# A change to a kernel

A Trainium2 kernel in Tile for eight cores. Each change is traced through the code before it is run; then its result is given, and at the end why.

## The inputs

From the reference program:

~~~python
kernel_name = 'mk_seq_postln_d1_jaxref_r4_1978d0'
~~~

The reference program's inputs, by name, type and shape, before any split over the cores:

~~~text
L0_attn_x: bfloat16 [4, 1024, 256]
L0_attn_Wq: bfloat16 [256, 256]
L0_attn_Wk: bfloat16 [256, 256]
L0_attn_Wv: bfloat16 [256, 256]
L0_attn_Wfc: bfloat16 [256, 256]
L0_ffn_router_weight: bfloat16 [32, 256]
L0_ffn_router_bias: bfloat16 [32]
L0_ffn_gate_w: bfloat16 [32, 128, 256]
L0_ffn_up_w: bfloat16 [32, 128, 256]
L0_ffn_down_w: bfloat16 [32, 256, 128]
L0_ffn_shared_gate_w: bfloat16 [256, 256]
L0_ffn_shared_up_w: bfloat16 [256, 256]
L0_ffn_shared_down_w: bfloat16 [256, 256]
~~~

## The kernel

This version passes the check below.

~~~python
import concourse.bass as bass
from concourse import mybir
from concourse.masks import make_identity
BF = mybir.dt.bfloat16
F32 = mybir.dt.float32
F16 = mybir.dt.float16
I32 = mybir.dt.int32
AF = mybir.ActivationFunctionType
OP = mybir.AluOpType
AX = mybir.AxisListType
def input_shard_spec():
    return {"L0_attn_x": (("core_a", "core_b"), "hbm", None)}
def layernorm(nc, sm, h, out, mag, tag):
    st = sm.tile([128, 4, 6], F32, name="st" + tag)
    mv = sm.tile([128, 4, 2], F32, name="mv" + tag)
    for j in range(4):
        nc.vector.bn_stats(out=st[:, j, :], in_=h(j))
    for j in range(4):
        nc.vector.bn_aggr(out=mv[:, j, :], in_=st[:, j, :])
    ve = sm.tile([128, 4], F32, name="ve" + tag)
    nc.vector.tensor_scalar(out=ve[:], in0=mv[:, :, 1], scalar1=1e-5, scalar2=None, op0=OP.add)
    rs = sm.tile([128, 4], F32, name="rs" + tag)
    nc.gpsimd.tensor_tensor(out=rs[:], in0=ve[:], in1=mag[:], op=OP.pow)
    nm = sm.tile([128, 4], F32, name="nm" + tag)
    nc.vector.scalar_tensor_tensor(out=nm[:], in0=mv[:, :, 0], scalar=-1.0, in1=rs[:], op0=OP.mult, op1=OP.mult)
    for j in range(4):
        if j % 2:
            nc.vector.tensor_scalar(out=out[:, j, :], in0=h(j), scalar1=mv[:, j, 0:1], scalar2=rs[:, j:j + 1],
                                    op0=OP.subtract, op1=OP.mult)
        else:
            nc.scalar.activation(out[:, j, :], h(j), AF.Identity, bias=nm[:, j:j + 1], scale=rs[:, j:j + 1])
def kernel(tc, ins, outs):
    nc = tc.nc
    out = outs[0]
    V, A, G, PE = nc.vector, nc.scalar, nc.gpsimd, nc.tensor
    x = ins["L0_attn_x"][:, :, :].rearrange("a b c -> (a b) c")
    gw = ins["L0_ffn_gate_w"][:, :, :].rearrange("e i h -> (e i) h")
    uw = ins["L0_ffn_up_w"][:, :, :].rearrange("e i h -> (e i) h")
    dw = ins["L0_ffn_down_w"][:, :, :].rearrange("e h i -> (e h) i")
    with tc.sbuf_pool(name="sb", bufs=1) as sb, tc.sbuf_pool(name="sm", bufs=1) as sm, \
            tc.tile_pool(name="dr", bufs=1, space=bass.MemoryType.DRAM) as dr, tc.sbuf_pool(name="wk", bufs=3) as wk:
        xp_ = sb.tile([128, 4, 256], BF, name="xp_")
        wq = sb.tile([128, 2, 256], BF, name="wq")
        wkk = sb.tile([128, 2, 256], BF, name="wkk")
        wv = sb.tile([128, 2, 256], BF, name="wv")
        rb1 = sm.tile([128, 32], BF, name="rb1")
        A.dma_start(out=xp_[:], in_=x.rearrange("(j p) c -> p j c", p=128))
        nc.sync.dma_start(out=wq[:], in_=ins["L0_attn_Wq"][:, :].rearrange("(b p) c -> p b c", p=128))
        A.dma_start(out=wkk[:], in_=ins["L0_attn_Wk"][:, :].rearrange("(b p) c -> p b c", p=128))
        nc.sync.dma_start(out=wv[:], in_=ins["L0_attn_Wv"][:, :].rearrange("(b p) c -> p b c", p=128))
        A.dma_start(out=rb1[:], in_=ins["L0_ffn_router_bias"][:].unsqueeze(0).to_broadcast([128, 32]))
        xT = sb.tile([128, 2, 512], BF, name="xT")
        WqkT = sb.tile([128, 2, 512], BF, name="WqkT")
        WvP = sb.tile([128, 2, 16, 2, 16], BF, name="WvP")
        WfT = sb.tile([128, 2, 256], BF, name="WfT")
        WrT = sb.tile([128, 2, 32], BF, name="WrT")
        sgT = sb.tile([128, 2, 256], BF, name="sgT")
        suT = sb.tile([128, 2, 256], BF, name="suT")
        sdT = sb.tile([128, 2, 256], BF, name="sdT")
        GT = sb.tile([128, 2, 4096], BF, name="GT")
        UT = sb.tile([128, 2, 4096], BF, name="UT")
        DT = sb.tile([128, 8192], BF, name="DT")
        tr = nc.sync.dma_start_transpose
        tr(out=WfT[:], in_=ins["L0_attn_Wfc"][:, :])
        tr(out=WrT[:], in_=ins["L0_ffn_router_weight"][:, :])
        tr(out=sgT[:], in_=ins["L0_ffn_shared_gate_w"][:, :])
        tr(out=suT[:], in_=ins["L0_ffn_shared_up_w"][:, :])
        tr(out=sdT[:], in_=ins["L0_ffn_shared_down_w"][:, :])
        for ck in range(8):
            r5 = slice(512 * ck, 512 * ck + 512)
            r10 = slice(1024 * ck, 1024 * ck + 1024)
            tr(out=GT[:, :, r5], in_=gw[r5, :])
            tr(out=UT[:, :, r5], in_=uw[r5, :])
            tr(out=DT[:, r10].unsqueeze(1), in_=dw[r10, :])
        idb = sb.tile([128, 128], BF, name="idb")
        make_identity(nc, idb[:])
        pi = sm.tile([128, 1], I32, name="pi")
        G.iota(pi[:], pattern=[[0, 1]], base=0, channel_multiplier=1)
        WfP = sb.tile([128, 2, 16, 256], BF, name="WfP")
        G.memset(WfP[:].rearrange("p a b c -> p (a b c)").bitcast(F32), 0.0)
        wz = sb.tile([128, 512], BF, name="wz")
        V.memset(wz[:], 0.0)
        mag = sm.tile([128, 4], F32, name="mag")
        V.memset(mag[:], -0.5)
        dum = sm.tile([128, 4], F32, name="dum")
        A.activation(dum[:], mag[:], AF.Exp)
        idh = sb.tile([128, 128], F16, name="idh")
        V.tensor_copy(idh[:], idb[:])
        pb = sm.tile([128, 2], I32, name="pb")
        V.tensor_single_scalar(out=pb[:, 0:1], in_=pi[:], scalar=1, op=OP.bitwise_and)
        V.tensor_single_scalar(out=pb[:, 1:2], in_=pi[:], scalar=16, op=OP.bitwise_and)
        mo = sm.tile([128, 2], F32, name="mo")
        ms = sm.tile([128, 2], F32, name="ms")
        V.tensor_copy(mo[:, 1:2], pb[:, 0:1])
        V.tensor_scalar(out=ms[:, 1:2], in0=pb[:, 1:2], scalar1=0.0625, scalar2=None, op0=OP.mult)
        V.tensor_scalar(out=mo[:, 0:1], in0=mo[:, 1:2], scalar1=-1.0, scalar2=1.0, op0=OP.mult, op1=OP.add)
        V.tensor_scalar(out=ms[:, 0:1], in0=ms[:, 1:2], scalar1=-1.0, scalar2=1.0, op0=OP.mult, op1=OP.add)
        wfd = dr.tile([256, 256], BF, name="wfd")
        G.dma_start(out=wfd[:, :].rearrange("(k p) o -> p k o", p=128), in_=WfT[:])
        for j in range(4):
            for s2 in range(2):
                G.dma_start(out=WfP[32 * j + 16 * s2:32 * j + 16 * s2 + 16, s2],
                            in_=wfd[:, :].rearrange("(h d) o -> d h o", d=16))
        Esel = sb.tile([32, 32, 128], F16, name="Esel")
        G.memset(Esel[:].rearrange("p a b -> p (a b)"), 1.0)
        G.affine_select(out=Esel[:], in_=Esel[:], pattern=[[-1, 32], [0, 128]], compare_op=OP.is_equal, fill=0.0,
                        base=0, channel_multiplier=1)
        ng = sm.tile([128, 32], I32, name="ng")
        G.iota(ng[:], pattern=[[1, 32]], base=0, channel_multiplier=0)
        nidx = sm.tile([128, 32], F32, name="nidx")
        G.tensor_scalar(out=nidx[:], in0=ng[:], scalar1=-1e-30, scalar2=None, op0=OP.mult)
        rb = sm.tile([128, 32], F32, name="rb")
        G.tensor_copy(rb[:], rb1[:])
        x1h = sb.tile([128, 4, 256], F16, name="x1h")
        x1T = sb.tile([128, 2, 512], F16, name="x1T")
        with tc.psum_pool(name="pa", bufs=1) as pa:
            def bank(shape, dt, name, b):
                return pa.tile(shape, dt, tag=name, name=name, offset=2048 * b)
            wm = bank([128, 512], F32, "wm", 3)
            for _ in range(10):
                PE.matmul(wm[:], lhsT=wz[:, 0:128], rhs=wz[:], start=True, stop=True)
            tp = [bank([128, 1024], BF, f"tp{i}", i) for i in range(3)]
            for j in range(4):
                for k in range(2):
                    PE.transpose(tp[0][:, 512 * k + 128 * j:512 * k + 128 * j + 128], xp_[:, j, 128 * k:128 * k + 128],
                                 idb[:])
            V.tensor_copy(xT[:].rearrange("p k r -> p (k r)"), tp[0][:])
            for w, o in ((wq, 0), (wkk, 256)):
                for b in range(2):
                    for k in range(2):
                        PE.transpose(tp[1][:, 512 * k + o + 128 * b:512 * k + o + 128 * b + 128],
                                     w[:, b, 128 * k:128 * k + 128], idb[:])
            A.copy(WqkT[:].rearrange("p k r -> p (k r)"), tp[1][:])
            for b in range(2):
                for k in range(2):
                    PE.transpose(tp[2][:, 256 * k + 128 * b:256 * k + 128 * b + 128], wv[:, b, 128 * k:128 * k + 128],
                                 idb[:])
            V.tensor_copy(WvP[:].rearrange("p k t o d -> p (k t) o d"),
                          tp[2][:, 0:512].rearrange("p (t d) -> p t d", d=16).unsqueeze(2).to_broadcast([128, 32, 2, 16]))
            xq = xT[:].rearrange("p k (q T) -> p k T q", T=4)
            qk = [bank([128, 512], F32, f"qk{T}", 4 + T) for T in range(4)]
            QKp = sb.tile([128, 4, 2, 16, 2, 16], F16, name="QKp")
            QKT = sb.tile([128, 4, 2, 32, 16], F16, name="QKT")
            K2 = sb.tile([128, 4, 16, 16], F16, name="K2")
            for T in range(4):
                for k in range(2):
                    PE.matmul(qk[T][:], lhsT=xq[:, k, T], rhs=WqkT[:, k, :], start=(k == 0), stop=(k == 1))
                for o in range(2):
                    dst = QKp[:, T, :, :, o, :].rearrange("p a h d -> p (a h) d")
                    src = qk[T][:].rearrange("p (n d) -> p n d", d=16)
                    if T == 0 and o == 1:
                        V.tensor_scalar(out=dst, in0=src, scalar1=mo[:, o:o + 1], scalar2=None, op0=OP.mult)
                    else:
                        A.activation(dst, src, AF.Copy, scale=mo[:, o:o + 1])
                V.transpose(QKT[:, T].rearrange("p a i h -> p a h i"), QKp[:, T].rearrange("p a h o d -> p a h (o d)"))
                if T % 2 == 1:
                    kv = QKT[:, T - 1:T + 1, 1].rearrange("p T (i o) h -> p T i o h", o=2)
                    V.tensor_tensor(out=K2[:, T - 1:T + 1], in0=kv[:, :, :, 0], in1=kv[:, :, :, 1], op=OP.add)
            vv = [bank([128, 4, 128], F32, f"vv{i}", i) for i in range(4)]
            VT = sb.tile([128, 64, 2, 16], F16, name="VT")
            V2 = sb.tile([128, 64, 32], F16, name="V2")
            xc = xT[:].rearrange("p k (b c n) -> p k c b n", c=4, n=16)
            for t in range(16):
                for k in range(2):
                    for c in range(4):
                        PE.matmul(vv[t // 4][32 * c:32 * c + 32, t % 4, :], lhsT=WvP[:, k, t].rearrange("p o d -> p (o d)"),
                                  rhs=xc[:, k, c], start=(k == 0), stop=(k == 1), tile_position=(0, 32 * c),
                                  skip_group_check=True)
                if t % 4 == 3:
                    src = vv[t // 4][:].rearrange("p t (j s n) -> p t j s n", s=2, n=16)
                    dst = VT[:].rearrange("p (j n) s t -> p t j s n", n=16)
                    for s2 in range(2):
                        A.activation(dst[:, t - 3:t + 1, :, s2], src[:, :, :, s2], AF.Copy, scale=ms[:, s2:s2 + 1])
            P = sb.tile([128, 2, 4, 8, 16], F16, name="P")
            Pn = sb.tile([128, 2, 4, 8, 16], F16, name="Pn")
            PT = sb.tile([128, 2, 4, 4, 32], F16, name="PT")
            at = sb.tile([128, 16, 4, 4, 4], F16, name="at")
            for hf in range(2):
                S = bank([128, 4, 512], F32, f"S{hf}", 4 - 4 * hf)
                for Tl in range(2):
                    T = 2 * hf + Tl
                    for sp in range(2):
                        for s2 in range(2):
                            for c in range(4):
                                for j in range(4):
                                    i = 16 * s2 + 4 * c + 2 * sp
                                    pj = slice(32 * j, 32 * j + 32)
                                    q = (Tl * 2 + sp) * 2 + s2
                                    PE.matmul(S[32 * c:32 * c + 32, j, 16 * q:16 * q + 16],
                                              lhsT=QKT[pj, T, 0, i:i + 2, :], rhs=K2[pj, T, i // 2, :],
                                              start=(q == 0), stop=False, tile_position=(32 * j, 32 * c),
                                              skip_group_check=True)
                Sv = S[:, :, 0:128].rearrange("p j (q t) -> p j q t", t=16)
                m = wk.tile([128, 4, 8], F16, tag="m", name="m")
                V.tensor_reduce(out=m[:], in_=Sv, axis=AX.X, op=OP.max, negate=True)
                for j in range(4):
                    PE.matmul(S[:, j, 0:128], lhsT=idh[:],
                              rhs=m[:, j].unsqueeze(2).to_broadcast([128, 8, 16]), start=False, stop=True,
                              skip_group_check=True)
                A.activation(P[:, hf], Sv, AF.Exp, scale=0.25)
                z = wk.tile([128, 4, 8], F32, tag="z", name="z")
                V.tensor_reduce(out=z[:], in_=P[:, hf], axis=AX.X, op=OP.add)
                rz = wk.tile([128, 4, 8], F32, tag="rz", name="rz")
                V.reciprocal(rz[:], z[:])
                V.tensor_tensor(out=Pn[:, hf], in0=P[:, hf], in1=rz[:].unsqueeze(3).to_broadcast([128, 4, 8, 16]),
                                op=OP.mult)
                V.transpose(PT[:, hf], Pn[:, hf].rearrange("p j (q s) t -> p j q (s t)", s=2))
                if hf == 0:
                    V.transpose(V2[:], VT[:].rearrange("p b s t -> p b (s t)"))
            A.activation(dum[:], P[:, 1, 0, 0, 0:4], AF.Silu)
            for hf in range(2):
                O = bank([128, 4, 512], F32, f"O{hf}", 4 - 4 * hf)
                for Tl in range(2):
                    T = 2 * hf + Tl
                    for sp in range(2):
                        for o in range(2):
                            for j in range(4):
                                for c in range(4):
                                    pc = slice(32 * c, 32 * c + 32)
                                    q = (Tl * 2 + sp) * 2 + o
                                    PE.matmul(O[32 * j:32 * j + 32, c, 16 * q:16 * q + 16],
                                              lhsT=V2[pc, j * 16 + sp * 8 + o * 4 + T, :],
                                              rhs=PT[pc, hf, j, Tl * 2 + sp, 16 * o:16 * o + 16],
                                              start=True, stop=True, tile_position=(32 * c, 32 * j),
                                              skip_group_check=True)
                    A.copy(at[:, :, :, :, T].rearrange("p h c n -> p c n h"),
                           O[:, :, 64 * Tl:64 * Tl + 64].rearrange("p c (n h) -> p c n h", h=16))
            F = [bank([128, 256], F32, f"F{j}", 4 + j) for j in range(4)]
            for j in range(4):
                for k in range(2):
                    PE.matmul(F[j][:, 128 * k:128 * k + 128], lhsT=xT[:, k, 128 * j:128 * j + 128], rhs=idb[:],
                              start=(k == 0), stop=False, skip_group_check=True)
            av = at[:].rearrange("p h c n T -> p h (c n T)")
            for h in range(16):
                for s2 in range(2):
                    for j in range(4):
                        pj = slice(32 * j, 32 * j + 32)
                        PE.matmul(F[j][64 * s2:64 * s2 + 64, :], lhsT=av[pj, h, :], rhs=WfP[pj, s2, h, :],
                                  start=False, stop=(h == 15), tile_position=(32 * j, 64 * s2), skip_group_check=True)
            layernorm(nc, sm, lambda j: F[j][:], x1h, mag, "a")
        wT = sb.tile([32, 512], F16, name="wT")
        with tc.psum_pool(name="pr", bufs=1) as pr:
            xp = pr.tile([128, 2, 512], F16, name="xp")
            for j in range(4):
                for k in range(2):
                    PE.transpose(xp[:, k, 128 * j:128 * j + 128], x1h[:, j, 128 * k:128 * k + 128], idh[:])
            A.copy(x1T[:, 0], xp[:, 0])
            V.tensor_copy(x1T[:, 1], xp[:, 1])
            L = pr.tile([128, 4, 32], F32, name="L")
            for j in range(4):
                for k in range(2):
                    PE.matmul(L[:, j, :], lhsT=x1T[:, k, 128 * j:128 * j + 128], rhs=WrT[:, k, :], start=(k == 0),
                              stop=(k == 1), skip_group_check=True)
            th = sm.tile([128, 4, 32], F32, name="th")
            A.activation(th[:], L[:], AF.Tanh, scale=0.5)
            sg = sm.tile([128, 4, 32], F32, name="sg")
            V.tensor_scalar(out=sg[:], in0=th[:], scalar1=0.5, scalar2=0.5, op0=OP.mult, op1=OP.add)
            sf = sm.tile([128, 4, 4, 8], F32, name="sf")
            sff = sf[:].rearrange("p j g e -> p j (g e)")
            V.tensor_tensor(out=sff, in0=sg[:], in1=rb[:].unsqueeze(1).to_broadcast([128, 4, 32]), op=OP.add)
            g8 = sm.tile([128, 4, 4, 8], F32, name="g8")
            for j in range(4):
                for g in range(4):
                    V.max(out=g8[:, j, g, :], in_=sf[:, j, g, :])
            gs = sm.tile([128, 4, 4], F32, name="gs")
            V.tensor_tensor(out=gs[:], in0=g8[:, :, :, 0], in1=g8[:, :, :, 1], op=OP.add)
            lo = sm.tile([128, 4, 2], F32, name="lo")
            hi = sm.tile([128, 4, 2], F32, name="hi")
            V.tensor_tensor(out=lo[:], in0=gs[:, :, 0:2], in1=gs[:, :, 2:4], op=OP.min)
            V.tensor_tensor(out=hi[:], in0=gs[:, :, 0:2], in1=gs[:, :, 2:4], op=OP.max)
            t1 = sm.tile([128, 4], F32, name="t1")
            t2 = sm.tile([128, 4], F32, name="t2")
            V.tensor_tensor(out=t1[:], in0=lo[:, :, 0], in1=lo[:, :, 1], op=OP.max)
            V.tensor_tensor(out=t2[:], in0=hi[:, :, 0], in1=hi[:, :, 1], op=OP.min)
            V.tensor_tensor(out=t1[:], in0=t1[:], in1=t2[:], op=OP.max)
            gm = sm.tile([128, 4, 4], F32, name="gm")
            V.tensor_tensor(out=gm[:], in0=gs[:], in1=t1[:].unsqueeze(2).to_broadcast([128, 4, 4]), op=OP.is_ge)
            tm = sm.tile([128, 4, 4, 8], F32, name="tm")
            tmf = tm[:].rearrange("p j g e -> p j (g e)")
            V.tensor_tensor(out=tm[:], in0=sf[:], in1=gm[:].unsqueeze(3).to_broadcast([128, 4, 4, 8]), op=OP.mult)
            V.tensor_tensor(out=tmf, in0=tmf, in1=nidx[:].unsqueeze(1).to_broadcast([128, 4, 32]), op=OP.add)
            m8 = sm.tile([128, 4, 8], F32, name="m8")
            for j in range(4):
                V.max(out=m8[:, j, :], in_=tmf[:, j, :])
            w = sm.tile([128, 4, 32], F32, name="w")
            V.tensor_tensor(out=w[:], in0=tmf, in1=m8[:, :, 3:4].to_broadcast([128, 4, 32]), op=OP.is_ge)
            V.tensor_tensor(out=w[:], in0=w[:], in1=sg[:], op=OP.mult)
            ws = sm.tile([128, 4], F32, name="ws")
            V.tensor_reduce(out=ws[:], in_=w[:], axis=AX.X, op=OP.add)
            V.tensor_scalar(out=ws[:], in0=ws[:], scalar1=1e-20, scalar2=0.4, op0=OP.add, op1=OP.mult)
            V.reciprocal(ws[:], ws[:])
            w16 = sm.tile([128, 4, 32], F16, name="w16")
            V.tensor_tensor(out=w16[:], in0=w[:], in1=ws[:].unsqueeze(2).to_broadcast([128, 4, 32]), op=OP.mult)
            wp = pr.tile([32, 512], F16, name="wp")
            for j in range(4):
                PE.transpose(wp[:, 128 * j:128 * j + 128], w16[:, j, :], idh[:])
            V.tensor_copy(wT[:], wp[:])
        ob = sb.tile([128, 4, 256], BF, name="ob")
        with tc.psum_pool(name="pm", bufs=2) as pm, tc.psum_pool(name="py", bufs=1) as py:
            y = py.tile([128, 4, 256], F32, name="y")
            def glu(gl, ul, e):
                g = pm.tile([128, 512], F32, tag="g", name="g")
                u = pm.tile([128, 512], F32, tag="u", name="u")
                for k in range(2):
                    PE.matmul(g[:], lhsT=gl(k), rhs=x1T[:, k], start=(k == 0), stop=(k == 1))
                for k in range(2):
                    PE.matmul(u[:], lhsT=ul(k), rhs=x1T[:, k], start=(k == 0), stop=(k == 1))
                sl = wk.tile([128, 512], F16, tag="sl", name="sl")
                A.activation(sl[:], g[:], AF.Silu)
                hd = wk.tile([128, 512], F16, tag="hd", name="hd")
                V.tensor_tensor(out=hd[:], in0=sl[:], in1=u[:], op=OP.mult)
                if e is None:
                    return hd
                wb = pm.tile([128, 512], F32, tag="wb", name="wb")
                PE.matmul(wb[:], lhsT=Esel[:, e, :], rhs=wT[:], start=True, stop=True)
                hw = wk.tile([128, 512], F16, tag="hw", name="hw")
                V.tensor_tensor(out=hw[:], in0=hd[:], in1=wb[:], op=OP.mult)
                return hw
            def down(hw, rhs, last):
                for j in range(4):
                    PE.matmul(y[:, j, :], lhsT=hw[:, 128 * j:128 * j + 128], rhs=rhs, start=False,
                              stop=last, skip_group_check=True)
            for j in range(4):
                PE.matmul(y[:, j, :], lhsT=idh[:], rhs=x1h[:, j, :], start=(j % 2 == 0), stop=False,
                          skip_group_check=True)
            prev = None
            items = [("s", k) for k in range(2)] + [("e", e) for e in range(32)]
            for n, (kind, i) in enumerate(items):
                cs = slice(128 * i, 128 * i + 128)
                if kind == "s":
                    hw = glu(lambda k: sgT[:, k, cs], lambda k: suT[:, k, cs], None)
                    rhs = sdT[:, i, :]
                else:
                    hw = glu(lambda k: GT[:, k, cs], lambda k: UT[:, k, cs], i)
                    rhs = DT[:, 256 * i:256 * i + 256]
                if prev is not None:
                    down(prev[0], prev[1], False)
                prev = (hw, rhs)
            down(prev[0], prev[1], True)
            layernorm(nc, sm, lambda j: y[:, j, :], ob, mag, "b")
        tc.no_sync_barrier()
        every = sb.tile([128, 8, 1024], BF, name="every")
        with tc.collective(replica_groups=[list(range(8))], shared_outs=[every[:]], sems=1) as cc:
            (recv,) = cc.sems
            cc.remote_dma_broadcast_einops(every[:], ob[:].rearrange("p j c -> p (j c)"), remote_sem=recv,
                                           repeat="R p f -> S p R f")
            cc.wait_inc(recv, 16, acquire=[every[:]])
        of = out[:, :, :].rearrange("a b c -> (a b) c").rearrange("(r p) c -> p r c", p=128)
        ev = every[:].rearrange("p r (j c) -> p (r j) c", j=4)
        for n in range(4):
            eng = nc.sync if n % 2 == 0 else nc.scalar
            eng.dma_start(out=of[:, 8 * n:8 * n + 8], in_=ev[:, 8 * n:8 * n + 8])
~~~

## The check

Each version is built for the chip and then run in the instruction-level simulator with its race detector on. The run must end, and the outputs must be finite and agree with the reference within bounds. A version can fail by a data race, a semaphore race, a deadlock, NaN or inf, wrong values, a read of memory that it has not written, or a refusal by the build. The simulator fills memory that was never written with NaN and refuses most reads of bytes that still belong to an earlier tile. Tile gives a tile its slot at its first write; tiles of one tag take their slots in the order in which the code first writes them, while other ready work may be reordered; a deadlock over slots is found when the kernel is built.

## Change 1, to the kernel above

~~~diff
--- before.py
+++ after.py
@@ -39,10 +39,12 @@
     dw = ins["L0_ffn_down_w"][:, :, :].rearrange("e h i -> (e h) i")
     with tc.sbuf_pool(name="sb", bufs=1) as sb, tc.sbuf_pool(name="sm", bufs=1) as sm, \
             tc.tile_pool(name="dr", bufs=1, space=bass.MemoryType.DRAM) as dr, tc.sbuf_pool(name="wk", bufs=3) as wk:
-        xp_ = sb.tile([128, 4, 256], BF, name="xp_")
-        wq = sb.tile([128, 2, 256], BF, name="wq")
-        wkk = sb.tile([128, 2, 256], BF, name="wkk")
-        wv = sb.tile([128, 2, 256], BF, name="wv")
+        abp = tc.sbuf_pool(name="ab", bufs=1)
+        ab = abp.__enter__()
+        xp_ = ab.tile([128, 4, 256], BF, name="xp_")
+        wq = ab.tile([128, 2, 256], BF, name="wq")
+        wkk = ab.tile([128, 2, 256], BF, name="wkk")
+        wv = ab.tile([128, 2, 256], BF, name="wv")
         rb1 = sm.tile([128, 32], BF, name="rb1")
         A.dma_start(out=xp_[:], in_=x.rearrange("(j p) c -> p j c", p=128))
         nc.sync.dma_start(out=wq[:], in_=ins["L0_attn_Wq"][:, :].rearrange("(b p) c -> p b c", p=128))
@@ -50,9 +52,9 @@
         nc.sync.dma_start(out=wv[:], in_=ins["L0_attn_Wv"][:, :].rearrange("(b p) c -> p b c", p=128))
         A.dma_start(out=rb1[:], in_=ins["L0_ffn_router_bias"][:].unsqueeze(0).to_broadcast([128, 32]))
         xT = sb.tile([128, 2, 512], BF, name="xT")
-        WqkT = sb.tile([128, 2, 512], BF, name="WqkT")
-        WvP = sb.tile([128, 2, 16, 2, 16], BF, name="WvP")
-        WfT = sb.tile([128, 2, 256], BF, name="WfT")
+        WqkT = ab.tile([128, 2, 512], BF, name="WqkT")
+        WvP = ab.tile([128, 2, 16, 2, 16], BF, name="WvP")
+        WfT = ab.tile([128, 2, 256], BF, name="WfT")
         WrT = sb.tile([128, 2, 32], BF, name="WrT")
         sgT = sb.tile([128, 2, 256], BF, name="sgT")
         suT = sb.tile([128, 2, 256], BF, name="suT")
@@ -76,9 +78,9 @@
         make_identity(nc, idb[:])
         pi = sm.tile([128, 1], I32, name="pi")
         G.iota(pi[:], pattern=[[0, 1]], base=0, channel_multiplier=1)
-        WfP = sb.tile([128, 2, 16, 256], BF, name="WfP")
+        WfP = ab.tile([128, 2, 16, 256], BF, name="WfP")
         G.memset(WfP[:].rearrange("p a b c -> p (a b c)").bitcast(F32), 0.0)
-        wz = sb.tile([128, 512], BF, name="wz")
+        wz = ab.tile([128, 512], BF, name="wz")
         V.memset(wz[:], 0.0)
         mag = sm.tile([128, 4], F32, name="mag")
         V.memset(mag[:], -0.5)
@@ -101,14 +103,20 @@
             for s2 in range(2):
                 G.dma_start(out=WfP[32 * j + 16 * s2:32 * j + 16 * s2 + 16, s2],
                             in_=wfd[:, :].rearrange("(h d) o -> d h o", d=16))
-        Esel = sb.tile([32, 32, 128], F16, name="Esel")
-        G.memset(Esel[:].rearrange("p a b -> p (a b)"), 1.0)
-        G.affine_select(out=Esel[:], in_=Esel[:], pattern=[[-1, 32], [0, 128]], compare_op=OP.is_equal, fill=0.0,
-                        base=0, channel_multiplier=1)
         ng = sm.tile([128, 32], I32, name="ng")
         G.iota(ng[:], pattern=[[1, 32]], base=0, channel_multiplier=0)
         nidx = sm.tile([128, 32], F32, name="nidx")
         G.tensor_scalar(out=nidx[:], in0=ng[:], scalar1=-1e-30, scalar2=None, op0=OP.mult)
+        io32 = sm.tile([32, 32], F32, name="io32")
+        G.tensor_copy(io32[:], ng[0:32, :])
+        ecol = sm.tile([32, 1], F16, name="ecol")
+        G.tensor_copy(ecol[:], pi[0:32, :])
+        tri = sm.tile([32, 32], F16, name="tri")
+        G.memset(tri[:], 1.0)
+        G.affine_select(out=tri[:], in_=tri[:], pattern=[[1, 32]], compare_op=OP.is_gt, fill=0.0, base=0,
+                        channel_multiplier=-1)
+        on1 = sm.tile([128, 1], F16, name="on1")
+        G.memset(on1[:], 1.0)
         rb = sm.tile([128, 32], F32, name="rb")
         G.tensor_copy(rb[:], rb1[:])
         x1h = sb.tile([128, 4, 256], F16, name="x1h")
@@ -117,7 +125,7 @@
             def bank(shape, dt, name, b):
                 return pa.tile(shape, dt, tag=name, name=name, offset=2048 * b)
             wm = bank([128, 512], F32, "wm", 3)
-            for _ in range(10):
+            for _ in range(6):
                 PE.matmul(wm[:], lhsT=wz[:, 0:128], rhs=wz[:], start=True, stop=True)
             tp = [bank([128, 1024], BF, f"tp{i}", i) for i in range(3)]
             for j in range(4):
@@ -130,7 +138,8 @@
                     for k in range(2):
                         PE.transpose(tp[1][:, 512 * k + o + 128 * b:512 * k + o + 128 * b + 128],
                                      w[:, b, 128 * k:128 * k + 128], idb[:])
-            A.copy(WqkT[:].rearrange("p k r -> p (k r)"), tp[1][:])
+            A.copy(WqkT[:, 0], tp[1][:, 0:512])
+            V.tensor_copy(WqkT[:, 1], tp[1][:, 512:1024])
             for b in range(2):
                 for k in range(2):
                     PE.transpose(tp[2][:, 256 * k + 128 * b:256 * k + 128 * b + 128], wv[:, b, 128 * k:128 * k + 128],
@@ -139,26 +148,27 @@
                           tp[2][:, 0:512].rearrange("p (t d) -> p t d", d=16).unsqueeze(2).to_broadcast([128, 32, 2, 16]))
             xq = xT[:].rearrange("p k (q T) -> p k T q", T=4)
             qk = [bank([128, 512], F32, f"qk{T}", 4 + T) for T in range(4)]
-            QKp = sb.tile([128, 4, 2, 16, 2, 16], F16, name="QKp")
-            QKT = sb.tile([128, 4, 2, 32, 16], F16, name="QKT")
-            K2 = sb.tile([128, 4, 16, 16], F16, name="K2")
-            for T in range(4):
-                for k in range(2):
-                    PE.matmul(qk[T][:], lhsT=xq[:, k, T], rhs=WqkT[:, k, :], start=(k == 0), stop=(k == 1))
-                for o in range(2):
-                    dst = QKp[:, T, :, :, o, :].rearrange("p a h d -> p (a h) d")
-                    src = qk[T][:].rearrange("p (n d) -> p n d", d=16)
-                    if T == 0 and o == 1:
-                        V.tensor_scalar(out=dst, in0=src, scalar1=mo[:, o:o + 1], scalar2=None, op0=OP.mult)
-                    else:
-                        A.activation(dst, src, AF.Copy, scale=mo[:, o:o + 1])
-                V.transpose(QKT[:, T].rearrange("p a i h -> p a h i"), QKp[:, T].rearrange("p a h o d -> p a h (o d)"))
-                if T % 2 == 1:
-                    kv = QKT[:, T - 1:T + 1, 1].rearrange("p T (i o) h -> p T i o h", o=2)
-                    V.tensor_tensor(out=K2[:, T - 1:T + 1], in0=kv[:, :, :, 0], in1=kv[:, :, :, 1], op=OP.add)
+            QKp = ab.tile([128, 4, 2, 16, 2, 16], F16, name="QKp")
+            QKT = ab.tile([128, 4, 2, 32, 16], F16, name="QKT")
+            K2 = ab.tile([128, 4, 16, 16], F16, name="K2")
+            with tc.manual_schedule(engines={mybir.EngineType.DVE}):
+                for T in range(4):
+                    for k in range(2):
+                        PE.matmul(qk[T][:], lhsT=xq[:, k, T], rhs=WqkT[:, k, :], start=(k == 0), stop=(k == 1))
+                    for o in range(2):
+                        dst = QKp[:, T, :, :, o, :].rearrange("p a h d -> p (a h) d")
+                        src = qk[T][:].rearrange("p (n d) -> p n d", d=16)
+                        if T == 0 and o == 1:
+                            V.tensor_scalar(out=dst, in0=src, scalar1=mo[:, o:o + 1], scalar2=None, op0=OP.mult)
+                        else:
+                            A.activation(dst, src, AF.Copy, scale=mo[:, o:o + 1])
+                    V.transpose(QKT[:, T].rearrange("p a i h -> p a h i"), QKp[:, T].rearrange("p a h o d -> p a h (o d)"))
+                    if T % 2 == 1:
+                        kv = QKT[:, T - 1:T + 1, 1].rearrange("p T (i o) h -> p T i o h", o=2)
+                        V.tensor_tensor(out=K2[:, T - 1:T + 1], in0=kv[:, :, :, 0], in1=kv[:, :, :, 1], op=OP.add)
             vv = [bank([128, 4, 128], F32, f"vv{i}", i) for i in range(4)]
-            VT = sb.tile([128, 64, 2, 16], F16, name="VT")
-            V2 = sb.tile([128, 64, 32], F16, name="V2")
+            VT = ab.tile([128, 64, 2, 16], F16, name="VT")
+            V2 = ab.tile([128, 64, 32], F16, name="V2")
             xc = xT[:].rearrange("p k (b c n) -> p k c b n", c=4, n=16)
             for t in range(16):
                 for k in range(2):
@@ -171,10 +181,10 @@
                     dst = VT[:].rearrange("p (j n) s t -> p t j s n", n=16)
                     for s2 in range(2):
                         A.activation(dst[:, t - 3:t + 1, :, s2], src[:, :, :, s2], AF.Copy, scale=ms[:, s2:s2 + 1])
-            P = sb.tile([128, 2, 4, 8, 16], F16, name="P")
-            Pn = sb.tile([128, 2, 4, 8, 16], F16, name="Pn")
-            PT = sb.tile([128, 2, 4, 4, 32], F16, name="PT")
-            at = sb.tile([128, 16, 4, 4, 4], F16, name="at")
+            P = ab.tile([128, 2, 4, 8, 16], F16, name="P")
+            Pn = ab.tile([128, 2, 4, 8, 16], F16, name="Pn")
+            PT = ab.tile([128, 2, 4, 4, 32], F16, name="PT")
+            at = ab.tile([128, 16, 4, 4, 4], F16, name="at")
             for hf in range(2):
                 S = bank([128, 4, 512], F32, f"S{hf}", 4 - 4 * hf)
                 for Tl in range(2):
@@ -231,28 +241,56 @@
                     PE.matmul(F[j][:, 128 * k:128 * k + 128], lhsT=xT[:, k, 128 * j:128 * j + 128], rhs=idb[:],
                               start=(k == 0), stop=False, skip_group_check=True)
             av = at[:].rearrange("p h c n T -> p h (c n T)")
-            for h in range(16):
-                for s2 in range(2):
-                    for j in range(4):
-                        pj = slice(32 * j, 32 * j + 32)
-                        PE.matmul(F[j][64 * s2:64 * s2 + 64, :], lhsT=av[pj, h, :], rhs=WfP[pj, s2, h, :],
-                                  start=False, stop=(h == 15), tile_position=(32 * j, 64 * s2), skip_group_check=True)
+            with tc.manual_schedule(engines={mybir.EngineType.PE}):
+                for h in range(16):
+                    for s2 in range(2):
+                        for j in range(4):
+                            pj = slice(32 * j, 32 * j + 32)
+                            PE.matmul(F[j][64 * s2:64 * s2 + 64, :], lhsT=av[pj, h, :], rhs=WfP[pj, s2, h, :],
+                                      start=False, stop=(h == 15), tile_position=(32 * j, 64 * s2), skip_group_check=True)
             layernorm(nc, sm, lambda j: F[j][:], x1h, mag, "a")
-        wT = sb.tile([32, 512], F16, name="wT")
-        with tc.psum_pool(name="pr", bufs=1) as pr:
-            xp = pr.tile([128, 2, 512], F16, name="xp")
+            abp.__exit__(None, None, None)
+            mop = tc.sbuf_pool(name="mo", bufs=1, reuse_waits="tile")
+            mo_ = mop.__enter__()
+            y = bank([128, 4, 256], F32, "y", 4)
+            xp = bank([128, 2, 512], F16, "xp", 0)
             for j in range(4):
                 for k in range(2):
                     PE.transpose(xp[:, k, 128 * j:128 * j + 128], x1h[:, j, 128 * k:128 * k + 128], idh[:])
             A.copy(x1T[:, 0], xp[:, 0])
             V.tensor_copy(x1T[:, 1], xp[:, 1])
-            L = pr.tile([128, 4, 32], F32, name="L")
+            L = bank([128, 4, 32], F32, "L", 1)
             for j in range(4):
                 for k in range(2):
                     PE.matmul(L[:, j, :], lhsT=x1T[:, k, 128 * j:128 * j + 128], rhs=WrT[:, k, :], start=(k == 0),
                               stop=(k == 1), skip_group_check=True)
             th = sm.tile([128, 4, 32], F32, name="th")
             A.activation(th[:], L[:], AF.Tanh, scale=0.5)
+            for j in range(4):
+                PE.matmul(y[:, j, :], lhsT=idh[:], rhs=x1h[:, j, :], start=(j % 2 == 0), stop=False,
+                          skip_group_check=True)
+            def glu(n, gl, ul, d=""):
+                g = bank([128, 512], F32, f"g{n}", 2 + n % 2)
+                u = bank([128, 512], F32, f"u{n}", 6 + n % 2)
+                for k in range(2):
+                    PE.matmul(g[:], lhsT=gl(k), rhs=x1T[:, k], start=(k == 0), stop=(k == 1))
+                for k in range(2):
+                    PE.matmul(u[:], lhsT=ul(k), rhs=x1T[:, k], start=(k == 0), stop=(k == 1))
+                sl = wk.tile([128, 512], F16, tag="sl" + d, name="sl")
+                A.activation(sl[:], g[:], AF.Silu)
+                hd = wk.tile([128, 512], F16, tag="hd" + d, name="hd")
+                V.tensor_tensor(out=hd[:], in0=sl[:], in1=u[:], op=OP.mult)
+                return hd
+            def down(hw, rhs, last=False):
+                for j in range(4):
+                    PE.matmul(y[:, j, :], lhsT=hw[:, 128 * j:128 * j + 128], rhs=rhs, start=False,
+                              stop=last, skip_group_check=True)
+            sh = []
+            for n in range(2):
+                cs = slice(128 * n, 128 * n + 128)
+                sh.append(glu(n, lambda k: sgT[:, k, cs], lambda k: suT[:, k, cs]))
+            for n in range(2):
+                down(sh[n], sdT[:, n, :])
             sg = sm.tile([128, 4, 32], F32, name="sg")
             V.tensor_scalar(out=sg[:], in0=th[:], scalar1=0.5, scalar2=0.5, op0=OP.mult, op1=OP.add)
             sf = sm.tile([128, 4, 4, 8], F32, name="sf")
@@ -282,64 +320,83 @@
             m8 = sm.tile([128, 4, 8], F32, name="m8")
             for j in range(4):
                 V.max(out=m8[:, j, :], in_=tmf[:, j, :])
+            sel = sm.tile([128, 4, 32], F16, name="sel")
+            V.tensor_tensor(out=sel[:], in0=tmf, in1=m8[:, :, 3:4].to_broadcast([128, 4, 32]), op=OP.is_ge)
+            cl = bank([32, 64], F32, "cl", 1)
+            for j in range(4):
+                PE.matmul(cl[:, 0:1], lhsT=sel[:, j, :], rhs=on1[:], start=(j == 0), stop=(j == 3),
+                          skip_group_check=True)
+            act = sm.tile([32, 1], F16, name="act")
+            V.tensor_scalar(out=act[:], in0=cl[:, 0:1], scalar1=0.5, scalar2=None, op0=OP.is_gt)
+            actf = sm.tile([32, 1], F32, name="actf")
+            V.tensor_scalar(out=actf[:], in0=cl[:, 0:1], scalar1=0.5, scalar2=None, op0=OP.is_gt)
+            PE.matmul(cl[:, 2:3], lhsT=tri[:], rhs=act[:], start=True, stop=True, skip_group_check=True)
+            pos = sm.tile([32, 1], F32, name="pos")
+            V.tensor_copy(pos[:], cl[:, 2:3])
+            oh = sm.tile([32, 33], F16, name="oh")
+            V.tensor_scalar(out=oh[:, 0:32], in0=io32[:], scalar1=pos[:, 0:1], scalar2=actf[:, 0:1], op0=OP.is_equal,
+                            op1=OP.mult)
+            PE.matmul(cl[0:1, 4:36], lhsT=ecol[:], rhs=oh[:, 0:32], start=True, stop=True, skip_group_check=True)
+            PE.matmul(cl[0:1, 36:37], lhsT=act[:], rhs=on1[0:32, :], start=True, stop=True, skip_group_check=True)
+            lst = sm.tile([1, 33], I32, name="lst")
+            V.tensor_copy(lst[:], cl[0:1, 4:37])
             w = sm.tile([128, 4, 32], F32, name="w")
-            V.tensor_tensor(out=w[:], in0=tmf, in1=m8[:, :, 3:4].to_broadcast([128, 4, 32]), op=OP.is_ge)
-            V.tensor_tensor(out=w[:], in0=w[:], in1=sg[:], op=OP.mult)
+            V.tensor_tensor(out=w[:], in0=sel[:], in1=sg[:], op=OP.mult)
             ws = sm.tile([128, 4], F32, name="ws")
             V.tensor_reduce(out=ws[:], in_=w[:], axis=AX.X, op=OP.add)
             V.tensor_scalar(out=ws[:], in0=ws[:], scalar1=1e-20, scalar2=0.4, op0=OP.add, op1=OP.mult)
             V.reciprocal(ws[:], ws[:])
             w16 = sm.tile([128, 4, 32], F16, name="w16")
             V.tensor_tensor(out=w16[:], in0=w[:], in1=ws[:].unsqueeze(2).to_broadcast([128, 4, 32]), op=OP.mult)
-            wp = pr.tile([32, 512], F16, name="wp")
+            wp = bank([32, 512], F16, "wp", 0)
             for j in range(4):
                 PE.transpose(wp[:, 128 * j:128 * j + 128], w16[:, j, :], idh[:])
+            wT = sb.tile([32, 512], F16, name="wT")
             V.tensor_copy(wT[:], wp[:])
-        ob = sb.tile([128, 4, 256], BF, name="ob")
-        with tc.psum_pool(name="pm", bufs=2) as pm, tc.psum_pool(name="py", bufs=1) as py:
-            y = py.tile([128, 4, 256], F32, name="y")
-            def glu(gl, ul, e):
-                g = pm.tile([128, 512], F32, tag="g", name="g")
-                u = pm.tile([128, 512], F32, tag="u", name="u")
-                for k in range(2):
-                    PE.matmul(g[:], lhsT=gl(k), rhs=x1T[:, k], start=(k == 0), stop=(k == 1))
-                for k in range(2):
-                    PE.matmul(u[:], lhsT=ul(k), rhs=x1T[:, k], start=(k == 0), stop=(k == 1))
-                sl = wk.tile([128, 512], F16, tag="sl", name="sl")
-                A.activation(sl[:], g[:], AF.Silu)
-                hd = wk.tile([128, 512], F16, tag="hd", name="hd")
-                V.tensor_tensor(out=hd[:], in0=sl[:], in1=u[:], op=OP.mult)
-                if e is None:
-                    return hd
-                wb = pm.tile([128, 512], F32, tag="wb", name="wb")
-                PE.matmul(wb[:], lhsT=Esel[:, e, :], rhs=wT[:], start=True, stop=True)
-                hw = wk.tile([128, 512], F16, tag="hw", name="hw")
-                V.tensor_tensor(out=hw[:], in0=hd[:], in1=wb[:], op=OP.mult)
-                return hw
-            def down(hw, rhs, last):
-                for j in range(4):
-                    PE.matmul(y[:, j, :], lhsT=hw[:, 128 * j:128 * j + 128], rhs=rhs, start=False,
-                              stop=last, skip_group_check=True)
-            for j in range(4):
-                PE.matmul(y[:, j, :], lhsT=idh[:], rhs=x1h[:, j, :], start=(j % 2 == 0), stop=False,
-                          skip_group_check=True)
-            prev = None
-            items = [("s", k) for k in range(2)] + [("e", e) for e in range(32)]
-            for n, (kind, i) in enumerate(items):
-                cs = slice(128 * i, 128 * i + 128)
-                if kind == "s":
-                    hw = glu(lambda k: sgT[:, k, cs], lambda k: suT[:, k, cs], None)
-                    rhs = sdT[:, i, :]
+            wl = bank([32, 512], F32, "wl", 0)
+            PE.matmul(wl[:], lhsT=oh[:, 0:32], rhs=wT[:], start=True, stop=True)
+            wls = sb.tile([32, 512], F16, name="wls")
+            V.tensor_copy(wls[:], wl[:])
+            wld = dr.tile([32, 512], F16, name="wld")
+            nc.sync.dma_start(out=wld[:, :], in_=wls[:])
+            wbs = mo_.tile([128, 28, 512], F16, name="wbs")
+            for c in range(7):
+                nc.sync.dma_start(out=wbs[:, 4 * c:4 * c + 4, :],
+                                  in_=wld[4 * c + 4:4 * c + 8, :].unsqueeze(0).to_broadcast([128, 4, 512]))
+            cnt = nc.values_load(lst[0:1, 32:33], min_val=0, max_val=32)
+            GTv = GT[:].rearrange("p k (e i) -> p k e i", i=128)
+            UTv = UT[:].rearrange("p k (e i) -> p k e i", i=128)
+            DTv = DT[:].rearrange("p (e h) -> p e h", h=256)
+            def expert(i, d):
+                ev = PE.value_load(lst[0:1, i:i + 1], min_val=0, max_val=31)
+                e = bass.ds(ev, 1)
+                hd = glu(i, lambda k: GTv[:, k, e, :], lambda k: UTv[:, k, e, :], d)
+                hw = wk.tile([128, 512], F16, tag="hw" + d, name="hw")
+                if i < 4:
+                    wb = bank([128, 512], F32, f"wb{i}", i % 2)
+                    PE.matmul(wb[:], lhsT=oh[:, i:i + 1].to_broadcast([32, 128]), rhs=wT[:], start=True, stop=True)
+                    V.tensor_tensor(out=hw[:], in0=hd[:], in1=wb[:], op=OP.mult)
                 else:
-                    hw = glu(lambda k: GT[:, k, cs], lambda k: UT[:, k, cs], i)
-                    rhs = DT[:, 256 * i:256 * i + 256]
-                if prev is not None:
-                    down(prev[0], prev[1], False)
-                prev = (hw, rhs)
-            down(prev[0], prev[1], True)
+                    V.tensor_tensor(out=hw[:], in0=hd[:], in1=wbs[:, i - 4, :], op=OP.mult)
+                return hw, DTv[:, e, :]
+            def run(i0, i1, prev):
+                for i in range(i0, i1):
+                    cur = expert(i, str(max(0, i0 - 12) // 4))
+                    if prev is not None:
+                        down(*prev)
+                    prev = cur
+                if i1 == 32:
+                    down(*prev)
+                    return
+                with tc.If(cnt > i1) as cmp:
+                    run(i1, i1 + 4, prev)
+                with cmp.Else():
+                    down(*prev)
+            run(0, 16, None)
+            ob = sb.tile([128, 4, 256], BF, name="ob")
             layernorm(nc, sm, lambda j: y[:, j, :], ob, mag, "b")
         tc.no_sync_barrier()
-        every = sb.tile([128, 8, 1024], BF, name="every")
+        every = mo_.tile([128, 8, 1024], BF, name="every")
         with tc.collective(replica_groups=[list(range(8))], shared_outs=[every[:]], sems=1) as cc:
             (recv,) = cc.sems
             cc.remote_dma_broadcast_einops(every[:], ob[:].rearrange("p j c -> p (j c)"), remote_sem=recv,
@@ -350,3 +407,4 @@
         for n in range(4):
             eng = nc.sync if n % 2 == 0 else nc.scalar
             eng.dma_start(out=of[:, 8 * n:8 * n + 8], in_=ev[:, 8 * n:8 * n + 8])
+        mop.__exit__(None, None, None)
~~~

### Trace

1. Hunks in order.
 - Pool `ab` is entered by hand after `wk`; it takes `xp_`, `wq`, `wkk`, `wv`, `WqkT`, `WvP`, `WfT`, `WfP`, `wz`, `QKp`, `QKT`, `K2`, `VT`, `V2`, `P`, `Pn`, `PT`, `at`.
 - `Esel` goes; `io32`, `ecol`, `tri`, `on1` come in `sm`.
 - Warm-up goes from 10 to 6; the `WqkT` copy is split over ACT and DVE.
 - `tc.manual_schedule` wraps the QK loop (DVE) and the F loop (PE).
 - `ab` closes after the first layernorm and pool `mo` opens with `reuse_waits="tile"`.
 - `pr`, `pm`, `py` vanish: `xp`, `L`, `y`, `g`, `u`, `cl`, `wp`, `wl`, `wb` become fixed banks of `pa`.
 - The shared experts move before the routing; `sel`, `cl`, `lst` make a compact list of active experts.
 - `wls` goes through DRAM `wld` into `wbs`; 32 static experts become `run`, with runtime indices and nested `tc.If`.
 - `every` moves to `mo`.

2. Is anything in `ab` used after `abp.__exit__`? The later code reads `xT` (sb), `x1h`, `x1T`, `idh`, `mag`, `WrT`, `sgT`, `suT`, `sdT`, `GT`, `UT`, `DT`, all outside `ab`. The last readers of `ab` are the F matmuls on `av` and `WfP`, before the exit. Nesting is wk, ab, exit, mo, exit, so it is stack-like.

3. Overlap of `mo` with `ab`. Bytes per partition of `ab`: 5120 for the inputs, 2048+2048+1024 for the weights, 16384 `WfP`, 1024 `wz`, 8192+8192+2048 for QK, 4096+4096 for V, 4×2048, in all 62464. `mo` needs 28672 + 16384 = 45056. `every` thus may cover bytes of `QKp` and `QKT`, while `wbs` and `every` have different tags and do not share. Local reuse is ordered by Tile's releases.
 A remote core writes `every`, so a slow core could still be reading `QKT`. The write is declared by `shared_outs=[every[:]]` in `tc.collective`, whose ready signals peers wait for, and the tile's slot must be free of `ab` first. The printed lines do not show the signal's own waits. This is the riskiest place in memory.

4. Space: `sb` holds about 3×16384 plus roughly 15 KiB. `wk` has tags `sl`, `hd`, then `sl`, `hd`, `hw` for "0" to "4": 17 × 3 × 1024 = 52224 bytes, plus the small ones. With `ab` at 62464 the sum is near 180 KiB with `sm`, well below about 208 KiB.

5. Banks. `y` is 4096 bytes at banks 4 and 5, over F0 and F1; its first write needs `x1h`, written by layernorm from F. Bank 0 is `xp`, `wp`, `wl`, `wb0`, `wb2`; bank 1 is `L`, `cl`, `wb1`, `wb3`; `g` is 2 or 3, `u` is 6 or 7. Nothing accumulates in `y`'s banks except `y`. `start=(j % 2 == 0)` clears bank 4 at j=0 and bank 5 at j=2; j=1 and j=3 find clear bits and overwrite. The Trainium skill's PSUM page says a first_mm clears bits of the whole 2 KiB bank, which is what this uses. The last `down` now has `last=False`; the same page states that last_mm has no observable effect.

6. The split copy: ACT reads `tp[1][:, 0:512]` and DVE `tp[1][:, 512:1024]`, one 2048-byte bank. Can they collide? Tile serializes two engines on one bank within a tensor, so these are ordered. Columns k=0 and k=1 go to the matching halves of `WqkT`.

7. Routing list. `tri` keeps 1 where `e - e' > 0`, so `tri` as lhsT yields pos[e] = number of active e' < e. `cl[:, 0:1]` sums `sel` over four groups, K=128, M=32, N=1. `act` is count > 0.5. `oh[e,i] = (i == pos[e]) * actf[e]`; the two pointer scalars are both F32. `cl[0:1, 4:36]` = ecolᵀ·oh is the list, and column 36 is the number of active experts; `lst` reads 4:37, exactly 33 written words. Later `start=True` matmuls in the bank clear bits and not data. Column 32 of `oh` is never written, but only `0:32` and `i < 4` are read. For an unused slot the `oh` column is zero, so expert 0 is run with weight 0: finite and adds nothing.

8. Weights. `wl` = ohᵀ·wT gives row i for slot i. For c=0, `wbs[:, 0:4]` takes rows 4:8; c=3 takes 16:20 into 12:16; c=6 takes 28:32 into 24:28. Use is `wbs[:, i - 4, :]`, i=4 gives row 4 and i=31 gives row 31. For i < 4, `oh[:, i:i+1].to_broadcast([32, 128])` as lhsT gives the same row on all 128 partitions. `wld` is a Tile DRAM tile, so write then read is tracked like `wfd`. `sel` in F16 holds 0 or 1 exactly, and `w = sel*sg` equals the old `w`.

9. Loop. `run(0,16,None)`: at i=0 no down; at i=8 down of 7; after i=15 `prev` is 15. If cnt > 16, `run(16,20,prev)` downs 15 to 18, then If cnt > 20 and so on; otherwise Else downs 15. The last call, 28 to 32, ends with `down(*prev)`. Every slot below cnt is added once. The `hw0` tile passed into the If is read in both branches; the inner code uses tags "1" to "4", so no new `hw` waits on a slot held outside. `g` and `u` banks inside are freed by readers issued earlier. No cycle over slots is seen.

10. Operands. `GTv[:, k, e, :]` is [128,1,128] as lhsT; QKT's lhsT was already three-dimensional. `DTv[:, e, :]` is [128,1,256] against a 256-wide output. e is at most 31, so no access leaves `GT`. Do the registers hold? One `PE.value_load` per expert, alive until its down, is two or three at once in program order; the Trainium skill does not give a register count. That remains open, not a fault.

11. Manual order. In the QK loop DVE order is scale, transpose T0, transpose T1, K2, each needing only earlier PE, ACT and DVE work. In the F loop PE order follows h, s2, j and every operand is produced before the block; each row tile j writes its own bank 4+j. Neither can wait on something behind it.

12. Weighing. No certain fault remains. Risks in order: `every` on reused bytes against a remote write, closed as far as printed by `shared_outs=[every[:]]`; then register use and values crossing `tc.If`. The forecast is that the build accepts it and the values agree with the reference.

Verdict before the run: it passes the check (chance of passing: 72 in 100).

### Result

The version passed the check.

## Why change 1 passed

A near version deadlocked:

~~~text
concourse.bass_interp.DeadlockException: Deadlock detected!
Tile hw_1819 (needed by I-1799, BassTileConditionalBlock from kernel.py::386) is waiting for a slot of tag 'hw' (without tag= or offset=, a tile's tag is its name) of pool 'wk' (bufs=3); only 2 of that tag's slots are held (by hw_1692, hw_1793), but this control-flow block can't start until as many are free as its body uses.
If the tiles on a line above must be live at the same time, raise bufs= for their tag or give some of them another tag.
Core 0, ins I-2375, BassTileRelease from test.py::544 deadlocked waiting for instruction I-1822, InstMatmult from kernel.py::281 to complete in instruction I-2375
[cut]
~~~

From that version to this one (the hunks that bear on the fault; 10 others are left out):

~~~diff
--- before.py
+++ after.py
@@ -265,5 +270,5 @@
                 PE.matmul(y[:, j, :], lhsT=idh[:], rhs=x1h[:, j, :], start=(j % 2 == 0), stop=False,
                           skip_group_check=True)
-            def glu(n, gl, ul):
+            def glu(n, gl, ul, d=""):
                 g = bank([128, 512], F32, f"g{n}", 2 + n % 2)
                 u = bank([128, 512], F32, f"u{n}", 6 + n % 2)
@@ -272,7 +277,7 @@
                 for k in range(2):
                     PE.matmul(u[:], lhsT=ul(k), rhs=x1T[:, k], start=(k == 0), stop=(k == 1))
-                sl = wk.tile([128, 512], F16, tag="sl", name="sl")
+                sl = wk.tile([128, 512], F16, tag="sl" + d, name="sl")
                 A.activation(sl[:], g[:], AF.Silu)
-                hd = wk.tile([128, 512], F16, tag="hd", name="hd")
+                hd = wk.tile([128, 512], F16, tag="hd" + d, name="hd")
                 V.tensor_tensor(out=hd[:], in0=sl[:], in1=u[:], op=OP.mult)
                 return hd
@@ -363,9 +368,9 @@
             UTv = UT[:].rearrange("p k (e i) -> p k e i", i=128)
             DTv = DT[:].rearrange("p (e h) -> p e h", h=256)
-            def expert(i):
+            def expert(i, d):
                 ev = PE.value_load(lst[0:1, i:i + 1], min_val=0, max_val=31)
                 e = bass.ds(ev, 1)
-                hd = glu(i, lambda k: GTv[:, k, e, :], lambda k: UTv[:, k, e, :])
-                hw = wk.tile([128, 512], F16, tag="hw", name="hw")
+                hd = glu(i, lambda k: GTv[:, k, e, :], lambda k: UTv[:, k, e, :], d)
+                hw = wk.tile([128, 512], F16, tag="hw" + d, name="hw")
                 if i < 4:
                     wb = bank([128, 512], F32, f"wb{i}", i % 2)
@@ -377,5 +382,5 @@
             def run(i0, i1, prev):
                 for i in range(i0, i1):
-                    cur = expert(i)
+                    cur = expert(i, str(max(0, i0 - 12) // 4))
                     if prev is not None:
                         down(*prev)
~~~

The weakest place is the tile carried across a branch. `run` passes `prev` into `with tc.If(cnt > i1) as cmp:`, and its `down(*prev)` stands inside both arms, so that `hw` slot cannot be freed before the block starts.

The message says of this block that it can't start until as many slots of the tag are free as its body uses. In the near version every expert used tag `hw`, with three slots in `wk`. Two were held, by hw_1692 and hw_1793, while the conditional block asked for more than remained. One of them is the carried `prev`, since every expert's tile had tag `hw` and the last reader of `prev` is inside the block. The message says that a BassTileRelease waits for I-1822, an InstMatmult at kernel.py::281; counted on from the printed hunks, that line is the matmul in `down` and kernel.py::386 is the `with tc.If`. Which tile that release belongs to is not printed. That cycle is found at build.

Here `cur = expert(i, str(max(0, i0 - 12) // 4))` gives suffix 0 for `run(0, 16, None)` and 1, 2, 3, 4 for i0 = 16, 20, 24, 28. With `tag="hw" + d`, the carried tile sits under the previous suffix, and the nested body's own tag has all three slots free. `sl` and `hd` follow the same scheme. The move into `ab` and `mo` makes space for the added tags; whether the tags would fit without it is not run.

On a chip. No chip run of this version is shown, and a pass in the simulator leaves that open.

The trace in hindsight. The forecast was right. Step 9 decided it: the inner code uses tags "1" to "4", so nothing waits on a slot held outside. It did not state the message's stricter condition, that this control-flow block can't start until as many slots of the tag are free as its body uses, and step 12 named values crossing `tc.If` but not their slots.

Recounted: `ab` 62464, `mo` 45056, 17 × 3 × 1024 = 52224 for `wk`'s main tags; the ranges of `wbs`, `lst` and the banks also hold. One statement is false, without effect on the forecast: step 2 lists `xT` among the tiles read after `abp.__exit__`, but its last readers are the `F[j]` matmuls with `lhsT=xT[:, k, 128 * j:128 * j + 128]`, before the exit.

Step 3 rested on unprinted signal waits and step 10 on an unprinted register count; the pass settles the first for the simulator only.

To carry over. When a tile is carried into nested `tc.If` blocks and its last reader is inside them, count per tag the slots held at block entry against those the whole body uses, as the message puts it; one cure is to give the carried tile a tag that the body does not allocate, as here, another is enough `bufs`.
